# A change to a kernel

A Trainium2 kernel in raw Bass. Each change is traced through the code before it is run; then its result is given, and at the end why.

## The inputs

From the reference program:

~~~python
kernel_name = 'mk_early_fusion_d1_tok_img1024_r4_8b0485'
~~~

The reference program's inputs, by name, type and shape:

~~~text
x: float32 [4, 512, 256, 4]
txt: float32 [4, 512, 256]
L0_tok_weight: float32 [256, 4]
L0_tok_weighted_sum: float32 [256, 256]
L0_attn_Wq: float32 [256, 1024]
L0_attn_Wk: float32 [256, 1024]
L0_attn_Wv: float32 [256, 1024]
L0_attn_Wg: float32 [256, 1024]
L0_attn_bg: float32 [1024]
L0_attn_Wo: float32 [1024, 256]
L0_ffn_wqkv: float32 [2, 256, 1536]
L0_ffn_q_scale: float32 [2, 64]
L0_ffn_k_scale: float32 [2, 64]
L0_ffn_wo: float32 [2, 512, 256]
L0_ffn_ln_g: float32 [2, 256]
L0_ffn_ln_b: float32 [2, 256]
L0_ffn_w1: float32 [2, 256, 1364]
L0_ffn_b1: float32 [2, 1364]
L0_ffn_w2: float32 [2, 682, 256]
L0_ffn_b2: float32 [2, 256]
~~~

## The kernel

This version passes the check below. Parts that the changes do not touch are left out, as marked.

~~~python
import concourse.bass as bass
from concourse import mybir
from contextlib import ExitStack
F32 = mybir.dt.float32
F32R = mybir.dt.float32r
BF16 = mybir.dt.bfloat16
I32 = mybir.dt.int32
ALU = mybir.AluOpType
ACT = mybir.ActivationFunctionType
AX = mybir.AxisListType
P = 128
B, N, D = 4, 1024, 256
# ... lines 13 to 17 left out
HEADS, DH = 16, 64
INNER = HEADS * DH
PAIRS = HEADS // 2
LH = 8
LINNER = LH * DH
LPAIRS = LH // 2
# ... lines 24 to 31 left out
MASKED = -1.0e37
LOWEST = -3.0e38
RSQRT_SEED = float(0x5F3759DF)
ROPE_BASE = 10000.0
WINDOW = 128
class Memory:
# ... lines 38 to 47 left out
    def place(self, at, end, *wanted):
        out = []
        for name, shape, dt in wanted:
            size = 2 if dt == BF16 else 4
            for n in shape[1:]:
                size *= n
            out.append(self.nc.alloc_sbuf_tensor_at(name, shape, dt, offset=at))
            at += (size + 31) // 32 * 32
            assert at <= end, (name, at, end)
        return out, at
def f32(ap):
    return ap.bitcast(F32)
class Count:
    def __init__(self, sem, credit):
        self.sem, self.credit = sem, credit
    def after(self, n):
        return self.sem, self.credit + n
    def room(self, n, slots):
        return self.sem, self.credit + n + 1 - slots
class Chain:
    def __init__(self, eng, sem):
        self.eng, self.sem, self.base, self.n = eng, sem, 0, 0
# ... lines 70 to 73 left out
    def mark(self, ins):
        self.n += 1
        ins.then_inc(self.sem, 1)
    def wait(self):
        self.eng.wait_ge(self.sem, self.base + self.n)
# ... lines 79 to 84 left out
def rsqrt(nc, chain, out, tmp, val, steps=3):
    chain(nc.vector.tensor_scalar(out.bitcast(I32), val.bitcast(I32), -0.5, RSQRT_SEED, ALU.mult, ALU.add))
    for _ in range(steps):
# ... lines 88 to 92 left out
class Stats:
    def __init__(self, st, n, groups, mean, rstd, tmp, dev):
        self.st, self.n, self.groups, self.mean, self.rstd, self.tmp, self.dev = st, n, groups, mean, rstd, tmp, dev
# ... lines 96 to 98 left out
    def variance(self, nc, chain):
        n, g = self.n, self.groups
        v = self.st.rearrange("p n (g k) -> p n g k", k=3)
        mean, rstd, tmp, dev = self.mean, self.rstd, self.tmp, self.dev
# ... lines 103 to 113 left out
def tok_phase(nc, s, mem, K, A):
    ps = K.ps
    NC = DP * KC
    JT = NIMG // P
    (xin, xth, xtl), _ = mem.place(mem.x, mem.const,
                                   ("tok_x", [P, JT, D * DP], F32),
                                   ("tok_xT_hi", [P, 2, NC, P], F32R),
                                   ("tok_xT_lo", [P, 2, NC, P], F32R))
    (wh, wl, ws, wrow), _ = mem.place(mem.tail, mem.end,
                                      ("tok_w_hi", [P, NC, D], F32R), ("tok_w_lo", [P, NC, D], F32R),
                                      ("tok_ws", [P, KC, D], F32), ("tok_wrow", [P, D * DP], F32))
    (wraw, bgrest, bgpart), _ = mem.place(mem.wb, mem.wa, ("tok_w_raw", [P, NC, D], F32),
                                          ("tok_bias_rest", [3, INNER], F32), ("tok_bias_part", [3, INNER], BF16))
    assert B == 4 and JT >= KC, "one of the four weight matrices of the attention is split a batch"
    x_t = A.x.rearrange("b (j p) i d -> b j p (i d)", p=P)
    with nc.Block() as block:
        @block.sync
        def _(sp):
            sp.dma_start(K.ident[:], A.ident).then_inc(s.ident.sem, 16)
# ... lines 133 to 135 left out
            with sp.Fori(0, B) as b:
# ... lines 137 to 140 left out
                sp.dma_start(K.H[:, bass.ds(TB * b + JT, TB - JT), :], A.txt.rearrange("b (j p) c -> p (b j) c", p=P)
                             [:, bass.ds((TB - JT) * b, TB - JT), :]).then_inc(s.txt_in.sem, 16)
            sp.wait_ge(*s.txt_in.after(16 * B))
        @block.scalar
        def _(act):
# ... lines 146 to 148 left out
            for d in range(DP):
                act.wait_ge(*s.tok_wraw.after(d + 1))
                w = slice(d * KC, (d + 1) * KC)
                nc.scalar.activation(wh[:, w], wraw[:, w], ACT.Copy).then_inc(s.tok_whi.sem, 1)
            def take(b, j):
                act.wait_ge(*s.tok_mm.after(JT * b + j + 1))
                nc.scalar.activation(K.H[:, bass.ds(TB * b + j, 1), :], ps[:, 4 + j % 2:5 + j % 2, 0:D],
                                     ACT.Copy).then_inc(s.tok_h.sem, 1)
            with act.Fori(0, B) as b:
                for j in range(JT):
                    act.wait_ge(*s.tok_mm.room(JT * b + j, 2))
                    for half in range(2):
                        act.wait_ge(*s.tok_xt.after(2 * (JT * b + j) + half + 1))
                        nc.scalar.activation(xth[:, j % 2, 4 * half:4 * half + 4, :].rearrange("p c t -> p (c t)"),
                                             ps[:, 2 * (j % 2) + half, :], ACT.Copy).then_inc(s.tok_hi.sem, 1)
                    if j:
                        take(b, j - 1)
                    if j >= JT - KC:
                        c = j - (JT - KC)
                        act.wait_ge(*s.attn_w.after(16 * len(K.attn_raw)))
                        nc.scalar.activation(K.attn_wh[:, bass.ds(b, 1), c], K.attn_wraw[:, bass.ds(b, 1), c],
                                             ACT.Copy).then_inc(s.attn_whi.sem, 1)
                take(b, JT - 1)
        @block.vector
        def _(dve):
# ... lines 174 to 176 left out
            dve.wait_ge(*s.ident.after(16))
# ... lines 178 to 197 left out
            for d in range(DP):
                dve.wait_ge(*s.tok_whi.after(d + 1))
                w = slice(d * KC, (d + 1) * KC)
                nc.vector.tensor_tensor(wl[:, w], wraw[:, w], f32(wh[:, w]), ALU.subtract).then_inc(s.tok_wlo.sem, 1)
            with dve.Fori(0, B) as b:
                for j in range(JT):
                    for half in range(2):
                        dve.wait_ge(*s.tok_hi.after(2 * (JT * b + j) + half + 1))
                        nc.vector.tensor_tensor(
# ... lines 207 to 209 left out
                            ALU.subtract).then_inc(s.tok_lo.sem, 1)
# ... lines 211 to 217 left out
        def _(pe):
            pe.wait_ge(*s.ident.after(16))
# ... lines 220 to 249 left out
def attention_phase(nc, s, mem, K, A):
    ps = K.ps
    H = K.H
# ... lines 253 to 259 left out
    (xth, xtl, th, og), _ = mem.place(
        mem.x, mem.const, ("attn_xT_hi", [P, KC, N], F32R), ("attn_xT_lo", [P, KC, N], F32R),
        ("attn_tanh", [P, 2, INNER], F32), ("attn_out", [P, 2, INNER], F32))
    (ks, vs, kv, oth, otl), _ = mem.place(
        mem.wb, mem.wa, ("attn_k", [P, 2, INNER], F32), ("attn_v", [P, 2, PAIRS, VC], F32),
        ("attn_kv", [P, PAIRS, OC], F32), ("attn_oT_hi", [P, PAIRS, P], F32R),
        ("attn_oT_lo", [P, PAIRS, P], F32R))
    (qt, ex, xn, o1, ones, mean, rs, tmp, dev, st, z, zd), _ = mem.place(
        mem.tail, mem.end, ("attn_qT", [P, PAIRS, 2 * P], F32), ("attn_exp", [P, 2, 512], F32),
        ("attn_xn", [P, 2, D], F32), ("attn_o1", [P, 2, 384], F32),
        ("attn_ones", [3, P], BF16), ("attn_mean", [P, TB], F32), ("attn_rstd", [P, TB], F32),
        ("attn_tmp", [P, TB], F32), ("attn_dev", [P, TB, 2], F32), ("attn_stats", [P, TB, 6], F32),
        ("attn_z", [P, 6], F32), ("attn_den", [P, 6], F32))
# ... lines 273 to 278 left out
    with nc.Block() as block:
        @block.sync
        def _(sp):
# ... lines 282 to 287 left out
        def _(pool):
# ... lines 289 to 293 left out
            nc.gpsimd.tensor_tensor(wol[:], woraw[:], f32(woh[:]), ALU.subtract).then_inc(s.attn_wo_lo.sem, 1)
        @block.scalar
        def _(act):
            nc.scalar.activation(woh[:], woraw[:], ACT.Copy).then_inc(s.attn_wo_hi.sem, 1)
            def xt_hi(t_bank, tile, hi_n, full_n):
                act.wait_ge(*s.attn_t_full.after(full_n + 1))
                nc.scalar.activation(xth[:, :, tile * P:(tile + 1) * P],
                                     ps[:, t_bank, 0:D].rearrange("p (c t) -> p c t", c=KC),
                                     ACT.Copy).then_inc(s.attn_t_hi.sem, 1)
# ... lines 303 to 314 left out
            def ot_hi(b, u, which):
                act.wait_ge(*s.attn_t_full.after(t_fill(b, u, 2) if which else t_fill(b, u, -3)))
                for half in range(2):
                    k = 3 * which + half
                    act.wait_ge(*s.attn_t_full.after(t_fill(b, u, k) + 1))
                    nc.scalar.activation(oth[:, 4 * half:4 * half + 4, :].rearrange("p c t -> p (c t)"),
                                         ps[:, 6 + k % 2], ACT.Copy).then_inc(s.attn_t_hi.sem, 1)
            def value(b, j, half):
                act.wait_ge(*s.attn_kv_mm.room(TB * b + j, 2))
                act.wait_ge(*s.attn_b_full.after(AB * b + 2 * j + half + 1))
                nc.scalar.activation(vs[:, j % 2, 4 * half:4 * half + 4, 0:P],
                                     ps[:, 2 + half].rearrange("p (m c) -> p m c", m=4),
                                     ACT.Copy).then_inc(s.attn_b_done.sem, 1)
# ... lines 328 to 361 left out
        def _(dve):
# ... lines 363 to 366 left out
            def normalise(tile, j):
                nc.vector.tensor_scalar(xn[:, j % 2], H[:, tile, :], mean[:, j:j + 1], rs[:, j:j + 1],
                                        ALU.subtract, ALU.mult).then_inc(s.attn_xn.sem, 1)
            def xt_lo(t_bank, tile, hi_n):
                dve.wait_ge(*s.attn_t_hi.after(hi_n + 1))
                cols = slice(tile * P, (tile + 1) * P)
                nc.vector.tensor_tensor(xtl[:, :, cols], ps[:, t_bank, 0:D].rearrange("p (c t) -> p c t", c=KC),
                                        f32(xth[:, :, cols]), ALU.subtract).then_inc(s.attn_t_done.sem, 1)
# ... lines 375 to 385 left out
            def feature(n, at, dst):
# ... lines 387 to 391 left out
                nc.vector.scalar_tensor_tensor(dst, src, 0.0, e, ALU.max, ALU.add).then_inc(s.attn_feat.sem, 1)
            def ot_lo(b, u, which):
                for half in range(2):
                    dve.wait_ge(*s.attn_t_hi.after(t_hi(b, u, 2 * which + half) + 1))
                    m = slice(4 * half, 4 * half + 4)
                    nc.vector.tensor_tensor(otl[:, m, :].rearrange("p c t -> p (c t)"), ps[:, 6 + (3 * which + half) % 2],
                                            f32(oth[:, m, :].rearrange("p c t -> p (c t)")),
                                            ALU.subtract).then_inc(s.attn_t_done.sem, 1)
            def residual(b, u, which):
                dve.wait_ge(*s.attn_t_full.after(t_fill(b, u, 3 * which + 2) + 1))
                tile = H[:, bass.ds(TB * b + 2 * u - 2 + which, 1), :]
                nc.vector.tensor_tensor(tile, ps[:, 6 + which % 2:7 + which % 2, 0:D], tile,
                                        ALU.add).then_inc(s.attn_t_done.sem, 1)
            def gated(b, n, *groups):
                for g in groups:
# ... lines 407 to 418 left out
                    nc.vector.scalar_tensor_tensor(og[:, n % 2, m0 * P:m1 * P], th[:, n % 2, m0 * P:m1 * P], 1.0,
                                                   o1[:, g % 2, 0:w * P], ALU.add, ALU.mult).then_inc(s.attn_o.sem, 1)
# ... lines 421 to 482 left out
        def _(pe):
            def xt(bank, xn_n, slot, fill_n):
# ... lines 485 to 557 left out
            for j in range(TB):
                xt(6 + j % 2, j, j % 2, j)
# ... lines 560 to 564 left out
            with pe.Fori(0, B) as b:
# ... lines 566 to 574 left out
                for u in range(TB // 2 + 1):
# ... lines 576 to 606 left out
                    if u:
                        for w in range(2):
                            xt(6 + w, TB * (b + 1) + 2 * u - 2 + w, w, t_fill(b, u, 6 + w))
                    if u < TB // 2:
                        outputs(b, u, 1, 2)
def wait(eng, count, n):
    if not isinstance(n, int) or n > 0:
        eng.wait_ge(*count.after(n))
def local_phase(nc, s, mem, K, A, layer):
    ps, X, H = K.ps, K.X, K.H
    wh, wl, woh, wol = K.qkv_h, K.qkv_l, K.wo_h, K.wo_l
    LW = KC * 3 * LINNER + LPAIRS * D
# ... lines 619 to 646 stand in the diff
            rebase and rebase(None)
            step(n, n % 2, True, n >= 1, n >= 2, n >= 3)
        with eng.Fori(2, T // 2) as p:
            rebase and rebase(p - 2)
            piece and piece(p - 2)
            for r in range(2):
                step(2 * p + r, r, True, True, True, True)
# ... lines 654 to 656 left out
    with nc.Block() as block:
        @block.sync
        def _(sp):
            sp.dma_start(flags[:], A.flags).then_inc(s.const_in.sem, 16)
# ... lines 661 to 663 left out
            for dst, src in ((cos[:], A.rope_cos), (sin[:], A.rope_sin), (prev[:], A.mask_prev),
                             (mask_o[:, P:2 * P], A.mask_cur), (mask_e[:, 0:P], A.mask_cur),
                             (mask_o[:, 0:P], A.mask_prev), (negs[:], A.negs),
                             (qks[:, 0, :], A.ffn_q_scale[layer:layer + 1].to_broadcast([P, DH])),
                             (qks[:, 1, :], A.ffn_k_scale[layer:layer + 1].to_broadcast([P, DH]))):
                sp.dma_start(dst, src).then_inc(s.const_in.sem, 16)
# ... lines 670 to 672 left out
            with sp.Fori(0, T // 2) as p:
                for r in range(2):
                    sp.wait_ge(*s.y_done.after(2 * p + r + 1))
                    sp.wait_ge(*K.rows_stored[r].after(16 * (layer * T // 2 + p)))
                    sp.dma_start(A.scratch[bass.ds((2 * p + r) * P + 1, P), :].rearrange("(o p) c -> p o c", o=1),
                                 X[:, bass.ds(2 * p + r, 1), P:D]).then_inc(K.rows_stored[r].sem, 16)
            sp.wait_ge(*K.mlp_in.after(16 * len(K.mlp_loads(layer)) * (layer + 1)))
        @block.gpsimd
# ... lines 681 to 699 stand in the diff
                pool.wait_ge(*s.rnorm.after(t + 1))
# ... lines 701 to 716 stand in the diff
                tile = bass.ds(t, 1)
                if layer == 0:
                    return nc.scalar.activation(dst, H[:, tile], ACT.Identity, bias=nmr[:, tile], scale=rs[:, tile])
                return nc.scalar.activation(dst, X[:, tile], ACT.Copy)
            def x_copy(t, r):
                normalise(xc[:, r:r + 1], t).then_inc(s.x_copied.sem, 1)
            def x_hi(t, r):
                wait(act, s.x_t, t + 1)
                nc.scalar.activation(xt[:, r, 0, :].rearrange("p (c w) -> p c w", w=XW)[:, :, 0:P],
                                     ps[:, XT, 0:D].rearrange("p (c w) -> p c w", c=KC),
                                     ACT.Copy).then_inc(s.x_hi.sem, 1)
            def exps(t, pair):
                wait(act, s.masked, 4 * t + pair + 1)
                if pair == 0:
                    wait(act, s.inverted, t)
                for e in range(2):
                    h = 2 * pair + e
                    v = pm[:, pair, e * 2 * P:(e + 1) * 2 * P]
                    last = nc.scalar.activation(v, v, ACT.Exp, bias=nb[:, h:h + 1], scale=-1.0,
                                                accum_out=rsum[:, h:h + 1])
                last.then_inc(s.exped.sem, 1)
            def probs_out(t, pair):
                wait(act, s.p_t, 4 * t + pair + 1)
# ... lines 740 to 748 stand in the diff
                    nc.scalar.activation(vv[:, r], ps[:, V], ACT.Copy).then_inc(s.v_done.sem, 1)
                if a:
                    wait(act, s.qk_full, n + 1)
                    wait(act, s.sq_summed, n)
                    nc.scalar.activation(sq[:], ps[:, QK:QK + 2], ACT.Square).then_inc(s.squared.sem, 1)
                if b:
                    for k, dst in enumerate((qt[:], kt[:, 1 - r])):
                        wait(act, s.qk_t, 2 * (n - 1) + k + 1)
                        nc.scalar.activation(dst.rearrange("p m t -> p (m t)"), ps[:, TQ + k],
                                             ACT.Copy).then_inc(s.qk_done.sem, 1)
                if c:
                    for pair in range(LPAIRS):
                        probs_out(n - 2, pair)
                if a:
                    x_hi(n + 1, 1 - r)
# ... lines 764 to 773 stand in the diff
            def ffn_piece(k):
                act.wait_ge(*K.mlp_in.after(16 * len(K.mlp_loads(layer)) * (layer + 1)))
                piece = bass.ds((FW // SPLITS) * k, FW // SPLITS)
                nc.scalar.activation(K.w_h[:, piece], K.w_raw[:, piece], ACT.Copy).then_inc(s.ffn_hi.sem, 1)
            if layer == 0:
                act.wait_ge(*s.stats.after(1))
            x_copy(0, 0)
            x_copy(1, 1)
            if layer == 0:
                act.wait_ge(*K.local_in.after(16 * len(K.local_loads(layer))))
                for piece in PIECES:
                    nc.scalar.activation(K.local_h[:, piece], K.local_raw[:, piece], ACT.Copy).then_inc(s.w_hi.sem, 1)
# ... lines 786 to 788 left out
        def _(dve):
            chain = Chain(dve, s.dve.sem)
            if layer == 0:
                Stats(K.h_stats[:], T, 2, mean[:], rs[:], tmp32[:], dev[:]).finish(nc, chain)
                nc.vector.scalar_tensor_tensor(nmr[:], mean[:], -1.0, rs[:], ALU.mult,
                                               ALU.mult).then_inc(s.stats.sem, 1)
            def x_lo(t, r):
# ... lines 796 to 801 stand in the diff
            def score(t, h, mask):
                pair, e = h // 2, h % 2
                bank, at = (QK if pair < 2 else TQ) + e, pair % 2 * 2 * P
                last = nc.vector.tensor_tensor_reduce(
                    pm[:, pair, e * 2 * P:(e + 1) * 2 * P], ps[:, bank, at:at + 2 * P],
                    mask[:], -8.0, -LOWEST, ALU.add, ALU.min, nb[:, h:h + 1])
                if e:
# ... lines 809 to 837 stand in the diff
                    wait(dve, s.qk_t, 2 * n)
                    w = bass.ds(n % TB, 1)
                    q = ps[:, QK:QK + 2].rearrange("p a (h d) -> p a h d", d=DH)
                    cw = cos[:, w].rearrange("p o a d -> p a o d").to_broadcast([P, 2, LH, DH])
                    nc.vector.tensor_tensor(t1[:].rearrange("p a (h d) -> p a h d", d=DH), q, cw, ALU.mult)
                    t2v = t2[:].rearrange("p a (h d) -> p a h d", d=DH)
                    for e in range(2):
                        here, there = slice(e * HF, (e + 1) * HF), slice((1 - e) * HF, (2 - e) * HF)
                        sw = sin[:, w, :, here].rearrange("p o a d -> p a o d").to_broadcast([P, 2, LH, HF])
                        last = nc.vector.tensor_tensor(t2v[:, :, :, here], q[:, :, :, there], sw, ALU.mult)
                    last.then_inc(s.turned.sem, 1)
                if d:
                    wait(dve, s.y_full, n - 2)
                    if layer == 0:
                        wait(dve, s.x_kept, n - 2)
# ... lines 853 to 883 stand in the diff
                    nc.vector.tensor_tensor(K.local_l[:, piece], K.local_raw[:, piece], f32(K.local_h[:, piece]),
                                            ALU.subtract).then_inc(s.w_lo.sem, 1)
# ... lines 886 to 891 stand in the diff
                                               qks[:, :, (1 - e) * HF:(2 - e) * HF].unsqueeze(1)
# ... lines 893 to 899 stand in the diff
                    chain.rebase(chain.base + chain.n)
                    return
                if before is None:
                    before = chain.base + chain.n
                else:
                    assert chain.n == PER_PAIR, (chain.n, PER_PAIR)
                chain.rebase(before + PER_PAIR * p)
            schedule(dve, step, rebase)
        @block.tensor
        def _(pe):
            def x_t(t, r):
                wait(pe, s.x_copied, t + 1)
                for c in range(KC):
                    last = nc.tensor.transpose(ps[:, XT, c * P:(c + 1) * P],
                                               xc[:, r, c * P:(c + 1) * P], K.ident[:])
                last.then_inc(s.x_t.sem, 1)
            def project(r, w, bank):
                cols = slice(w * LINNER, (w + 1) * LINNER)
                for c in range(KC):
                    at = XW * c - c
                    last = matmul3(nc, ps[:, bank], xt[:, r, 0, at:at + P], xt[:, r, 1, at:at + P],
                                   wh[:, c, cols], wl[:, c, cols], c == 0, c == KC - 1)
                return last
            def score(half):
                bank = QK if half == 0 else TQ
                for pair in (2 * half, 2 * half + 1):
                    for e in range(2):
                        rows, at = slice(e * DH, (e + 1) * DH), pair % 2 * 2 * P
                        last = nc.tensor.matmul(ps[:, bank + e, at:at + 2 * P], qt[rows, pair, :],
# ... lines 929 to 935 stand in the diff
                last.then_inc(s.p_t.sem, 1)
            def values():
                for pair in range(LPAIRS):
                    for w in range(2):
                        for e in range(2):
                            h = 2 * pair + e
                            last = nc.tensor.matmul(ps[e * DH:(e + 1) * DH, OT, pair * P:(pair + 1) * P],
                                                    vv[:, w, h * DH:(h + 1) * DH],
# ... lines 944 to 955 stand in the diff
                if a:
                    wait(pe, s.turned, n)
                    wait(pe, s.masked, 4 * (n - 1) - 2)
                    project(r, 0, QK)
                    project(r, 1, QK + 1).then_inc(s.qk_full.sem, 1)
                if b:
                    wait(pe, s.rotated, n)
                    wait(pe, s.masked, 4 * (n - 1))
                    for k in range(2):
                        for m in range(LPAIRS):
# ... lines 966 to 975 stand in the diff
                        cols = slice(m * P, (m + 1) * P)
                        last = matmul3(nc, ps[:, OT, 0:D], oth[:, cols], otl[:, cols], woh[:, m, :], wol[:, m, :],
# ... lines 978 to 997 stand in the diff
                        wait(pe, s.turned, n + 1)
                    score(0)
# ... lines 1000 to 1005 stand in the diff
            if layer == 0:
                pe.wait_ge(*s.w_lo.after(len(PIECES)))
            schedule(pe, step)
def mlp_phase(nc, s, mem, K, A, layer, last_layer):
    ps, X = K.ps, K.X
    w1h, w1l, w2h, w2l = K.w1_h, K.w1_l, K.w2_h, K.w2_l
# ... lines 1012 to 1015 left out
    n = f"m{layer}_"
    (sh, hn, hf, nh, nl, gl, uf, uh, ul, xb, st, mean, rs, tmp, dev), _ = mem.place(
        K.mlp_end, mem.end, (n + "shifted", [P, 2, G, P], F32), (n + "hn", [P, G, D], F32),
# ... lines 1019 to 1021 left out
        (n + "mean", [P, G], F32), (n + "rstd", [P, G], F32), (n + "tmp", [P, G], F32), (n + "dev", [P, G, 4], F32))
# ... lines 1023 to 1029 left out
    with nc.Block() as block:
        @block.sync
        def _(sp):
# ... lines 1033 to 1036 left out
            with sp.Fori(0, NG // 2) as p:
                for r in range(2):
# ... lines 1039 to 1043 left out
                    sp.dma_start(sh[:, 1 - r], A.scratch[bass.ds((g + 1) % NG * GT, GT), :]
                                 .rearrange("(j p) c -> p j c", p=P)).then_inc(s.sh_in[1 - r].sem, 16)
            if last_layer:
                out = A.out.rearrange("b (j p) c -> p (b j) c", p=P)
                with sp.Fori(0, NG // 2) as p:
                    for r in range(2):
                        sp.wait_ge(*s.y_done.after(G * (2 * p + r) + G))
                        sp.dma_start(out[:, bass.ds(G * (2 * p + r), G), :], X[:, bass.ds(G * (2 * p + r), G), :]
# ... lines 1052 to 1059 left out
        def _(pool):
            with pool.Fori(0, NG) as g:
                if not last_layer:
                    pool.wait_ge(*s.local_hi.after(g + 1))
                    piece = bass.ds(K.local_piece * g, K.local_piece)
                    nc.gpsimd.tensor_tensor(K.local_l[:, piece], K.local_raw[:, piece], f32(K.local_h[:, piece]),
                                            ALU.subtract)
                tiles = bass.ds(G * g, G)
                pool.wait_ge(*s.y_done.room(G * g + G - 1, G))
                nc.gpsimd.tensor_tensor(xb[:], X[:, tiles], K.b2[:, layer].unsqueeze(1).to_broadcast([P, G, D]),
                                        ALU.add).then_inc(s.based.sem, 1)
                if last_layer:
                    pool.wait_ge(*s.based.after(2 * g + 1))
                    nc.gpsimd.tensor_tensor(xb[:], xb[:], K.H[:, tiles], ALU.add).then_inc(s.based.sem, 1)
        @block.scalar
        def _(act):
            def hidden_hi(c, at):
                act.wait_ge(*s.u.after(at + 1))
                act.wait_ge(*s.w2_done.room(at, 2))
                nc.scalar.activation(uh[rest(c), c % 2], uf[rest(c), c % 2], ACT.Copy).then_inc(s.u_hi.sem, 1)
            def normed_hi(r, count):
                for c in range(KC):
                    act.wait_ge(*s.hf.after(KC * count + c + 1))
                    nc.scalar.activation(nh[:, r, c], hf[:, c], ACT.Copy).then_inc(s.n_hi.sem, 1)
            def group(g, r):
                for c in range(C):
# ... lines 1086 to 1095 left out
                    if c == 2 and not last_layer:
                        act.wait_ge(*K.local_in.after(16 * len(K.local_loads(layer)) * (layer + 2)))
                        piece = bass.ds(K.local_piece * g, K.local_piece)
                        nc.scalar.activation(K.local_h[:, piece], K.local_raw[:, piece],
                                             ACT.Copy).then_inc(s.local_hi.sem, 1)
# ... lines 1101 to 1105 left out
        def _(dve):
# ... lines 1107 to 1118 left out
            def normalise(g, r):
                first = G * (g % NG)
                for j in range(G):
                    nc.vector.tensor_scalar(hn[:, j:j + 1, 0:P], X[:, bass.ds(first + j, 1), 0:P], mean[:, j:j + 1],
                                            rs[:, j:j + 1], ALU.subtract, ALU.mult)
                    last = nc.vector.tensor_scalar(hn[:, j, P:D], sh[:, r, j], mean[:, j:j + 1], rs[:, j:j + 1],
                                                   ALU.subtract, ALU.mult)
                last.then_inc(s.normed.sem, 1)
            def scaled(count):
                for c in range(KC):
                    dve.wait_ge(*s.n_t.after(KC * count + c + 1))
                    nc.vector.tensor_scalar(hf[:, c], ps[:, 6 + c], K.lg[:, layer, c:c + 1], K.lb[:, layer, c:c + 1],
                                            ALU.mult, ALU.add).then_inc(s.hf.sem, 1)
            def normed_lo(r, count):
                for c in range(KC):
                    dve.wait_ge(*s.n_hi.after(KC * count + c + 1))
                    nc.vector.tensor_tensor(nl[:, r, c], hf[:, c], f32(nh[:, r, c]), ALU.subtract).then_inc(s.n_lo.sem, 1)
            def hidden(c, at, between=None):
                bank, rows, col = 2 * (c % 2), rest(c), c if c < HC else 2 * HC
                dve.wait_ge(*s.gelu.after(at + 1))
                nc.vector.scalar_tensor_tensor(uf[rows, c % 2], ps[rows, bank], K.b1[rows, layer, col:col + 1],
                                               gl[rows, c % 2], ALU.add, ALU.mult).then_inc(s.u.sem, 1)
                between and between()
                dve.wait_ge(*s.u_hi.after(at + 1))
                nc.vector.tensor_tensor(ul[rows, c % 2], uf[rows, c % 2], f32(uh[rows, c % 2]),
                                        ALU.subtract).then_inc(s.u_lo.sem, 1)
            def residual(g):
                dve.wait_ge(*s.w2_done.after(C * (g + 1)))
                dve.wait_ge(*s.based.after((2 if last_layer else 1) * (g + 1)))
                for j in range(G):
                    nc.vector.tensor_tensor(X[:, bass.ds(G * g + j, 1)], ps[:, 4 + j // 2:5 + j // 2, j % 2 * D:(j % 2 + 1) * D],
                                            xb[:, j:j + 1], ALU.add).then_inc(s.y_done.sem, 1)
# ... lines 1151 to 1184 left out
        def _(pe):
# ... lines 1186 to 1229 left out
class TokCounts:
    def __init__(self, count):
        self.ident = count("ident")
# ... lines 1233 to 1270 left out
class LocalCounts:
    def __init__(self, count, first):
# ... lines 1273 to 1279 left out
        self.const_in = count("const_in")
# ... lines 1281 to 1283 left out
        self.rnorm = count("rnorm")
        self.rotated = count("rotated")
        self.set = count("set")
        self.ffn_hi = count("ffn_hi")
        self.x_t = count("x_t")
        self.x_hi = count("x_hi")
# ... lines 1290 to 1299 stand in the diff
        self.squared = count("squared")
        self.v_full = count("v_full")
        self.o_full = count("o_full")
        self.v_done = count("v_done")
        self.qk_done = count("qk_done")
        self.dve = count("dve")
        self.x_copied = count("x_copied")
        self.x_done = count("x_done")
        self.scored = count("scored")
# ... lines 1309 to 1315 stand in the diff
        self.y_done = count("y_done", 4)
        self.based = count("based")
        self.local_hi = count("local_hi")
        self.u = count("u", 2)
        self.w2_done = count("w2_done", 2)
        self.u_hi = count("u_hi")
# ... lines 1322 to 1333 left out
class Arrays:
    def __init__(self, aps, out, scratch):
# ... lines 1336 to 1352 left out
        self.flags = aps["flags"]
        self.ident = aps["ident"]
        self.mask_cur = aps["mask_cur"]
        self.mask_prev = aps["mask_prev"]
        self.negs = aps["negs"]
# ... lines 1358 to 1363 left out
def build(nc, names, aps, out):
    mem = Memory(nc)
    ctx = ExitStack()
    with ctx:
        credited = []
        def count(name, credit=0):
            c = Count(ctx.enter_context(nc.semaphore("s_" + name)), credit)
            if credit:
                credited.append(c)
            return c
        K = Kept()
        tok_s, attention_s = TokCounts(count), AttentionCounts(count)
        local_s = [LocalCounts(lambda name, credit=0: count(f"l{layer}_{name}", credit), layer == 0) for layer in range(2)]
        mlp_s = [MlpCounts(lambda name, credit=0: count(f"m{layer}_{name}", credit)) for layer in range(2)]
        A = Arrays(dict(zip(names, aps)), out,
                   nc.dram_tensor("shifted", [N * B + 1, P], F32, kind="Internal").ap())
        K.ps = ctx.enter_context(nc.psum_tensor("ps", [P, 8, 512], F32))
        (K.H, K.X), _ = mem.place(mem.h, mem.const, ("h", [P, T, D], F32), ("x", [P, T, D], F32))
        (K.ident, K.b1, K.b2, K.lg, K.lb, K.zrow, K.attn_bgrows, K.h_stats), _ = mem.place(
            mem.const, mem.wb, ("ident", [P, P], F32),
# ... lines 1384 to 1387 left out
        (K.attn_wh, K.attn_wl, K.attn_woh, K.attn_wol), _ = mem.place(
            mem.wa, mem.tail, ("attn_w_hi", [P, 4, KC, INNER], F32R), ("attn_w_lo", [P, 4, KC, INNER], F32R),
            ("attn_wo_hi", [P, PAIRS, D], F32R), ("attn_wo_lo", [P, PAIRS, D], F32R))
        (K.attn_wraw,), at = mem.place(mem.wa + 4 * KC * INNER * 4, mem.tail, ("attn_w_raw", [P, 4, KC, INNER], F32))
        (K.attn_woraw,), _ = mem.place(at + PAIRS * D * 4, mem.tail, ("attn_wo_raw", [P, PAIRS, D], F32))
        K.attn_raw = [(K.attn_wraw[:, n], w.rearrange("(c p) n -> p c n", p=P))
                      for n, w in enumerate((A.attn_Wq, A.attn_Wk, A.attn_Wv, A.attn_Wg))]
        K.attn_raw.append((K.attn_woraw[:], A.attn_Wo.rearrange("(m p) n -> p m n", p=P)))
        K.attn_bias = A.attn_bg.rearrange("(a n) -> a n", a=1).to_broadcast([3, INNER])
        F = HC * P
        K.ffn_consts = [(K.b2[:], A.ffn_b2.rearrange("(a l) n -> a l n", a=1).to_broadcast([P, 2, D]))]
        for layer in range(2):
# ... lines 1400 to 1408 left out
        (K.local_h, K.local_l), _ = mem.place(mem.wb, mem.wa, ("local_w_hi", [P, LW], F32R), ("local_w_lo", [P, LW], F32R))
        (K.local_raw,), _ = mem.place(mem.wb + LW * 4, mem.wa, ("local_w_raw", [P, LW], F32))
        K.qkv_h, K.qkv_l, K.qkv_raw = (w[:, 0:QW].rearrange("p (c n) -> p c n", c=KC)
                                       for w in (K.local_h, K.local_l, K.local_raw))
        K.wo_h, K.wo_l, K.wo_raw = (w[:, QW:LW].rearrange("p (m n) -> p m n", n=D)
                                    for w in (K.local_h, K.local_l, K.local_raw))
        K.local_piece = LW // (T // 4)
        (K.w_h, K.w_l), K.mlp_end = mem.place(mem.wa, mem.tail, ("ffn_w_hi", [P, FW], F32R), ("ffn_w_lo", [P, FW], F32R))
        (K.w_raw,), _ = mem.place(mem.wa + FW * 4, mem.tail, ("ffn_w_raw", [P, FW], F32))
# ... lines 1418 to 1421 left out
        K.w1_h, K.w1_l, K.w1_raw = w1_of(K.w_h), w1_of(K.w_l), w1_of(K.w_raw)
        K.w2_h, K.w2_l, K.w2_raw = w2_of(K.w_h), w2_of(K.w_l), w2_of(K.w_raw)
# ... lines 1424 to 1434 left out
        K.local_loads, K.mlp_loads = local_loads, mlp_loads
        K.local_in, K.mlp_in = count("local_in"), count("mlp_in")
        K.rows_stored = [count(f"rows_stored{r}", 16) for r in range(2)]
        with nc.Block() as block:
            @block.gpsimd
            def _(pool):
# ... lines 1441 to 1444 left out
        for layer in range(2):
            local_phase(nc, local_s[layer], mem, K, A, layer)
            mlp_phase(nc, mlp_s[layer], mem, K, A, layer, layer == 1)
def arrays(inputs):
# ... lines 1449 to 1460 left out
    cos = np.stack([both(c * scale, c * scale), both(c / scale, c / scale)], 1)
    sin = np.stack([both(-sn * scale, sn * scale), both(-sn / scale, sn / scale)], 1)
# ... lines 1463 to 1468 left out
    out["flags"] = np.tile(np.where(first, 0.0, 1.0).astype(np.float32), (P, 1))
    out["negs"] = np.tile(np.where(first, MASKED, 0.0).astype(np.float32), (P, 1))
# ... lines 1471 to 1483 left out
~~~

## The check

Each version is built for the chip and then run in the instruction-level simulator with its race detector on. The run must end, and the outputs must be finite and agree with the reference within bounds. A version can fail by a data race, a semaphore race, a deadlock, NaN or inf, wrong values, a read of memory that it has not written, or a refusal by the build. The simulator fills memory that was never written with NaN and refuses most reads of bytes that still belong to an earlier tile.

## Change 1, to the kernel above

~~~diff
--- before.py
+++ after.py
@@ -619,28 +619,28 @@
     PIECES = [slice(i, i + LW // 4) for i in range(0, LW, LW // 4)]
     XW = P + 2
     HF = DH // 2
-    (idle, one, xc, xt, sq, t1, t2, qt, kt, vv, pm, pt, on, spread, oth, otl, cos, sin, mask_e, mask_o, prev, flags, negs, qks,
-     ss, rn, tmp, nb, rsum, rinv, mean, rs, nmr, tmp32, dev), _ = mem.place(
+    (idle, xc, xt, sq, t1, t2, qt, kt, vv, pm, pt, oth, otl, cos, sin, mask_e, mask_o, prev, flags, negs, qks,
+     ss, ssc, rn, tmp, nb, rsum, rinv, mean, rs, nmr, tmp32, dev), _ = mem.place(
         K.mlp_end, mem.end,
-        (f"l{layer}_idle", [P, 1], F32), (f"l{layer}_one", [P, 1], F32), (f"l{layer}_x", [P, 2, D], F32),
+        (f"l{layer}_idle", [P, 1], F32), (f"l{layer}_x", [P, 2, D], F32),
         (f"l{layer}_xT", [P, 2, 2, 2 * XW], F32R), (f"l{layer}_sq", [P, 2, LINNER], F32),
         (f"l{layer}_t1", [P, 2, LINNER], F32), (f"l{layer}_t2", [P, 2, LINNER], F32),
         (f"l{layer}_qT", [P, LPAIRS, P], F32),
         (f"l{layer}_kT", [P, 2, LPAIRS, P], F32), (f"l{layer}_v", [P, 2, LINNER], F32),
         (f"l{layer}_probs", [P, LPAIRS, 4 * P], F32), (f"l{layer}_probsT", [P, LPAIRS, 4 * P], F32),
-        (f"l{layer}_oT", [P, LINNER], F32), (f"l{layer}_spread", [P, LINNER], F32), (f"l{layer}_oT_hi", [P, LINNER], F32R),
+        (f"l{layer}_oT_hi", [P, LINNER], F32R),
         (f"l{layer}_oT_lo", [P, LINNER], F32R), (f"l{layer}_cos", [P, TB, 2, DH], F32),
         (f"l{layer}_sin", [P, TB, 2, DH], F32), (f"l{layer}_mask_even", [P, 2 * P], F32),
         (f"l{layer}_mask_odd", [P, 2 * P], F32), (f"l{layer}_mask_prev", [P, P], F32),
         (f"l{layer}_flags", [P, T // 2], F32), (f"l{layer}_negs", [P, T // 2], F32),
-        (f"l{layer}_qkscale", [P, 2, DH], F32), (f"l{layer}_ss", [P, 2 * LH], F32),
+        (f"l{layer}_qkscale", [P, 2, DH], F32), (f"l{layer}_ss", [P, 2 * LH, 2], F32), (f"l{layer}_ss_kept", [P, 2 * LH], F32),
         (f"l{layer}_rnorm", [P, 2 * LH], F32), (f"l{layer}_tmp", [P, 2 * LH], F32),
         (f"l{layer}_negmax", [P, LH], F32), (f"l{layer}_rowsum", [P, LH], F32),
         (f"l{layer}_rowinv", [P, LH], F32), (f"l{layer}_mean", [P, T], F32),
         (f"l{layer}_rstd", [P, T], F32), (f"l{layer}_shift", [P, T], F32),
         (f"l{layer}_tmp32", [P, T], F32), (f"l{layer}_dev", [P, T, 2], F32))
     QK, V, TQ, OT = 0, 2, 3, 7
-    XT, RB = 5, 6
+    XT = 5
     PT = (5, 6, 5, 6)
     def schedule(eng, step, rebase=None, piece=None):
         for n in range(4):
@@ -681,19 +681,25 @@
         def _(pool):
             nc.gpsimd.memset(K.w1_raw[:, :, 2 * HC * P + HR:2 * HC * P + GR], 0.0)
             nc.gpsimd.memset(K.w_raw[:, KC * W1C + HC * D:FW], 0.0).then_inc(s.padded.sem, 1)
-            nc.gpsimd.memset(one[:], 1.0)
+            nc.gpsimd.memset(ss[:], 1e-24)
             nc.gpsimd.memset(kt[:, 1], 0.0)
             nc.gpsimd.memset(vv[:, 1], 0.0)
             nc.gpsimd.memset(xt[:, 1].bitcast(F32), 0.0).then_inc(s.set.sem, 1)
-            def spread_out(t):
-                wait(pool, s.r_t, t)
+            def normalise(t, r):
                 pool.wait_ge(*s.inverted.after(t + 1))
-                wide = rinv[:].unsqueeze(2).to_broadcast([P, LH, DH])
-                nc.gpsimd.tensor_tensor(spread[:].rearrange("p (h d) -> p h d", d=DH), wide,
-                                        one[:].unsqueeze(2).to_broadcast([P, LH, DH]), ALU.mult).then_inc(s.spread.sem, 1)
-            def window(t, late=True):
+                for pair in range(LPAIRS):
+                    v = pm[:, pair].rearrange("p (e k) -> p e k", e=2)
+                    nc.gpsimd.tensor_tensor(v, v, rinv[:, 2 * pair:2 * pair + 2].unsqueeze(2).to_broadcast([P, 2, 2 * P]),
+                                            ALU.mult).then_inc(s.scaled.sem, 1)
+            def even_mask(t):
+                wait(pool, s.masked, 4 * (t - 1))
+                nc.gpsimd.tensor_tensor(mask_e[:, P:2 * P], prev[:], negs[:, bass.ds(t // 2, 1)].to_broadcast([P, P]),
+                                        ALU.add).then_inc(s.mask_set.sem, 1)
+            def window(t, r, late=True):
                 if late:
-                    spread_out(t - 2)
+                    normalise(t - 2, r)
+                if r == 1:
+                    even_mask(t - 1)
                 pool.wait_ge(*s.turned.after(t + 1))
                 nc.gpsimd.tensor_tensor(t1[:], t1[:], t2[:], ALU.add).then_inc(s.summed.sem, 1)
                 pool.wait_ge(*s.summed.after(t + 1))
@@ -701,16 +707,17 @@
                 r = t1[:].rearrange("p a (h d) -> p (a h) d", d=DH)
                 nc.gpsimd.tensor_tensor(r, r, rn[:].unsqueeze(2).to_broadcast([P, 2 * LH, DH]),
                                         ALU.mult).then_inc(s.rotated.sem, 1)
+            pool.wait_ge(*s.const_in.after(160))
             for t in range(4):
-                window(t, t >= 2)
+                window(t, t % 2, t >= 2)
             with pool.Fori(2, T // 2) as p:
-                window(2 * p)
+                window(2 * p, 0)
                 pool.wait_ge(*s.ffn_hi.after(p - 1))
                 piece = bass.ds((FW // SPLITS) * (p - 2), FW // SPLITS)
                 nc.gpsimd.tensor_tensor(K.w_l[:, piece], K.w_raw[:, piece], f32(K.w_h[:, piece]), ALU.subtract)
-                window(2 * p + 1)
+                window(2 * p + 1, 1)
             for t in (T - 2, T - 1):
-                spread_out(t)
+                normalise(t, t % 2)
         @block.scalar
         def _(act):
             def normalise(dst, t):
@@ -740,9 +747,8 @@
                 nc.scalar.activation(pt[:, pair], ps[:, PT[pair]], ACT.Copy).then_inc(s.p_done.sem, 1)
             def step(n, r, a, b, c, d):
                 if d:
-                    wait(act, s.o_norm, n - 2)
-                    wait(act, s.y_full, n - 3)
-                    nc.scalar.activation(oth[:], on[:], ACT.Copy).then_inc(s.o_hi.sem, 1)
+                    wait(act, s.o_full, n - 2)
+                    nc.scalar.activation(oth[:], ps[:, OT], ACT.Copy).then_inc(s.o_hi.sem, 1)
                 if c:
                     wait(act, s.v_full, n - 1)
                     wait(act, s.o_full, n - 2)
@@ -764,10 +770,6 @@
                     x_copy((n + 2) % T, r)
                     if layer == 0:
                         normalise(X[:, bass.ds(n, 1)], n).then_inc(s.x_kept.sem, 1)
-                if c:
-                    wait(act, s.r_t, n - 1)
-                    wait(act, s.o_done, n - 2)
-                    nc.scalar.activation(on[:], ps[:, RB], ACT.Copy).then_inc(s.r_out.sem, 1)
                 if b:
                     for pair in range(LPAIRS):
                         exps(n - 1, pair)
@@ -796,6 +798,7 @@
                 wait(dve, s.x_hi, t + 1)
                 hi, lo = (xt[:, r, k, :].rearrange("p (c w) -> p c w", w=XW)[:, :, 0:P] for k in (0, 1))
                 nc.vector.tensor_tensor(lo, ps[:, XT, 0:D].rearrange("p (c w) -> p c w", c=KC), f32(hi), ALU.subtract)
+            def x_edge(t, r):
                 flag = 1.0 if r else flags[:, bass.ds(t // 2 % (T // 2), 1)]
                 nc.vector.tensor_scalar(xt[:, r, :, XW - 1:XW], f32(xt[:, 1 - r, :, 2 * XW - 3:2 * XW - 2]), flag, None,
                                         ALU.mult).then_inc(s.x_done.sem, 1)
@@ -809,29 +812,26 @@
                     last.then_inc(s.masked.sem, 1)
             def rnorm(k):
                 if k == 0:
-                    return nc.vector.tensor_scalar(ss[:], ss[:], 1e-24, None, ALU.max)
+                    return nc.vector.tensor_reduce(ssc[:], ss[:], AX.X, ALU.max)
                 if k == 1:
-                    return nc.vector.tensor_scalar(rn[:].bitcast(I32), ss[:].bitcast(I32), -0.5, RSQRT_SEED,
+                    return nc.vector.tensor_scalar(rn[:].bitcast(I32), ssc[:].bitcast(I32), -0.5, RSQRT_SEED,
                                                    ALU.mult, ALU.add)
                 if k % 3 == 2:
                     return nc.vector.tensor_tensor(tmp[:], rn[:], rn[:], ALU.mult)
                 if k % 3 == 0:
-                    return nc.vector.scalar_tensor_tensor(tmp[:], tmp[:], -0.5, ss[:], ALU.mult, ALU.mult)
+                    return nc.vector.scalar_tensor_tensor(tmp[:], tmp[:], -0.5, ssc[:], ALU.mult, ALU.mult)
                 return nc.vector.scalar_tensor_tensor(rn[:], tmp[:], 1.5, rn[:], ALU.add, ALU.mult)
             LAST = 10
             def step(n, r, a, b, c, d):
                 mask = mask_o if r == 0 else mask_e
-                if b and r == 1:
-                    chain(nc.vector.tensor_scalar(mask_e[:, P:2 * P], prev[:], negs[:, bass.ds((n - 1) // 2, 1)], None,
-                                                  ALU.add))
                 if c:
                     wait(dve, s.exped, 4 * (n - 1))
-                    wait(dve, s.spread, n - 2)
+                    wait(dve, s.scaled, 4 * (n - 2))
                     nc.vector.reciprocal(rinv[:], rsum[:]).then_inc(s.inverted.sem, 1)
                 if d:
                     wait(dve, s.o_hi, n - 2)
                     wait(dve, s.y_full, n - 3)
-                    nc.vector.tensor_tensor(otl[:], on[:], f32(oth[:]), ALU.subtract).then_inc(s.o_done.sem, 1)
+                    nc.vector.tensor_tensor(otl[:], ps[:, OT], f32(oth[:]), ALU.subtract).then_inc(s.o_done.sem, 1)
                 if a:
                     wait(dve, s.squared, n + 1)
                     wait(dve, s.summed, n)
@@ -853,31 +853,35 @@
                     tile = X[:, bass.ds(n - 3, 1), :]
                     nc.vector.tensor_tensor(tile, ps[:, OT:OT + 1, 0:D], tile, ALU.add).then_inc(s.y_done.sem, 1)
                 if a:
-                    nc.vector.tensor_reduce(ss[:], sq[:].rearrange("p a (h d) -> p (a h) d", d=DH), AX.X,
+                    nc.vector.tensor_reduce(ss[:, :, 0], sq[:].rearrange("p a (h d) -> p (a h) d", d=DH), AX.X,
                                             ALU.add).then_inc(s.sq_summed.sem, 1)
-                    wait(dve, s.sq_summed, n + 1)
-                    chain(rnorm(0))
-                    wait(dve, s.rotated, n)
-                    chain(rnorm(1))
-                    chain.mark(rnorm(2))
                     x_lo(n + 1, 1 - r)
+                k = 0
                 for h in range(LH):
                     if b:
+                        if h == 0 and r == 1:
+                            wait(dve, s.mask_set, (n + 1) // 2)
                         if h % 4 == 0:
                             wait(dve, s.masked, 4 * (n - 1) + h // 2)
                             wait(dve, s.scored, 2 * (n - 1) + h // 4 + 1)
                             nc.vector.memset(idle[:], 0.0)
                         score(n - 1, h, mask)
-                    if a:
-                        chain.wait()
-                        if 3 + h < LAST:
-                            chain.mark(rnorm(3 + h))
-                        else:
-                            rnorm(LAST).then_inc(s.rnorm.sem, 1)
-                if c:
-                    wait(dve, s.o_full, n - 1)
-                    wait(dve, s.r_out, n - 1)
-                    nc.vector.tensor_tensor(on[:], ps[:, OT], on[:], ALU.mult).then_inc(s.o_norm.sem, 1)
+                    if a and h == 1:
+                        x_edge(n + 1, 1 - r)
+                    if a and h >= 2:
+                        for _ in range(2):
+                            if k == 0:
+                                wait(dve, s.sq_summed, n + 1)
+                            if k == 1:
+                                wait(dve, s.rotated, n)
+                            if k:
+                                chain.wait()
+                            if k < LAST:
+                                chain.mark(rnorm(k))
+                            elif k == LAST:
+                                rnorm(LAST).then_inc(s.rnorm.sem, 1)
+                                break
+                            k += 1
             if layer == 0:
                 for k, piece in enumerate(PIECES):
                     dve.wait_ge(*s.w_hi.after(k + 1))
@@ -886,6 +890,7 @@
             dve.wait_ge(*s.set.after(1))
             dve.wait_ge(*s.const_in.after(160))
             x_lo(0, 0)
+            x_edge(0, 0)
             nc.vector.tensor_tensor(cos[:], cos[:], qks[:].unsqueeze(1).to_broadcast([P, TB, 2, DH]), ALU.mult)
             for e in range(2):
                 last = nc.vector.tensor_tensor(sin[:, :, :, e * HF:(e + 1) * HF], sin[:, :, :, e * HF:(e + 1) * HF],
@@ -893,7 +898,7 @@
                                                .to_broadcast([P, TB, 2, HF]), ALU.mult)
             chain(last)
             before = None
-            PER_PAIR = 1 + 2 * LAST
+            PER_PAIR = 2 * LAST
             def rebase(p):
                 nonlocal before
                 if p is None:
@@ -929,7 +934,7 @@
                                                 kt[rows, :, pair, :], start=True, stop=True)
                 last.then_inc(s.scored.sem, 1)
             def probs_t(t, pair):
-                wait(pe, s.exped, 4 * t + pair + 1)
+                wait(pe, s.scaled, 4 * t + pair + 1)
                 for k in range(4):
                     last = nc.tensor.transpose(ps[:, PT[pair], k * P:(k + 1) * P],
                                                pm[:, pair, k * P:(k + 1) * P], K.ident[:])
@@ -944,12 +949,6 @@
                                                     pt[:, pair, (2 * e + w) * P:(2 * e + w + 1) * P],
                                                     start=(w == 0), stop=(w == 1))
                 last.then_inc(s.o_full.sem, 1)
-            def inverses():
-                for pair in range(LPAIRS):
-                    last = nc.tensor.transpose(ps[:, RB, pair * P:(pair + 1) * P],
-                                               spread[:, pair * P:(pair + 1) * P],
-                                               K.ident[:])
-                last.then_inc(s.r_t.sem, 1)
             def step(n, r, a, b, c, d):
                 if a or b:
                     wait(pe, s.x_done, n + 1)
@@ -966,10 +965,6 @@
                             last = nc.tensor.transpose(ps[:, TQ + k, m * P:(m + 1) * P], t1[:, k, m * P:(m + 1) * P],
                                                        K.ident[:])
                         last.then_inc(s.qk_t.sem, 1)
-                if c:
-                    probs_t(n - 2, 0)
-                    wait(pe, s.r_out, n - 2)
-                    probs_t(n - 2, 1)
                 if d:
                     wait(pe, s.o_done, n - 2)
                     for m in range(LPAIRS):
@@ -978,20 +973,21 @@
                                        m == 0, m == LPAIRS - 1)
                     last.then_inc(s.y_full.sem, 1)
                 if c:
+                    wait(pe, s.x_done, n + 1)
+                    probs_t(n - 2, 0)
+                    wait(pe, s.p_done, 4 * (n - 2))
+                    probs_t(n - 2, 1)
+                if b:
+                    wait(pe, s.v_done, n - 1)
+                    project(1 - r, 2, V).then_inc(s.v_full.sem, 1)
+                if c:
                     for pair in (2, 3):
                         wait(pe, s.p_done, 4 * (n - 2) + pair - 1)
                         probs_t(n - 2, pair)
-                if b:
-                    wait(pe, s.v_done, n - 1)
-                    project(1 - r, 2, V).then_inc(s.v_full.sem, 1)
                 if a:
                     if c:
                         wait(pe, s.p_done, 4 * (n - 2) + 3)
                     x_t(n + 1, 1 - r)
-                if c:
-                    wait(pe, s.spread, n - 1)
-                    wait(pe, s.p_done, 4 * (n - 1))
-                    inverses()
                 if b:
                     wait(pe, s.qk_done, 2 * n)
                     if a:
@@ -1000,6 +996,7 @@
                     score(1)
                 if c:
                     wait(pe, s.v_done, n - 1)
+                    wait(pe, s.p_done, 4 * (n - 1))
                     wait(pe, s.y_done, n - 2)
                     values()
             x_t(0, 0)
@@ -1290,10 +1287,9 @@
         self.exped = count("exped")
         self.p_t = count("p_t")
         self.p_done = count("p_done")
-        self.r_t = count("r_t")
-        self.r_out = count("r_out")
-        self.spread = count("spread")
         self.inverted = count("inverted")
+        self.scaled = count("scaled")
+        self.mask_set = count("mask_set")
         self.sq_summed = count("sq_summed")
         self.o_hi = count("o_hi")
         self.qk_full = count("qk_full")
@@ -1309,7 +1305,6 @@
         self.masked = count("masked")
         self.o_done = count("o_done")
         self.y_full = count("y_full")
-        self.o_norm = count("o_norm")
 class MlpCounts:
     def __init__(self, count):
         self.normed = count("normed", 1)
~~~

### Trace

1. The hunks in order.
- Placement: drops `one`, `on`, `spread`; widens `ss` to `[P, 2 * LH, 2]`; adds `ssc`; drops bank name `RB` (6).
- Pool: memsets `ss` to 1e-24; `normalise` scales `pm` by `rinv` and counts `scaled`; `even_mask` writes half of `mask_e` and counts `mask_set`; a `const_in` wait is added.
- ACT: `oth` is now copied from `ps[:, OT]` after `o_full`; the `on` copy from `RB` goes.
- DVE `x_lo`: split into `x_lo` and `x_edge`, the latter counting `x_done`.
- DVE step: `rnorm(0)` becomes a reduce of `ss` into `ssc`; the reciprocal waits `scaled`; `otl` reads `OT`; the rnorm chain moves to h >= 2; `PER_PAIR` is `2 * LAST`; `x_edge(0, 0)` is added.
- PE: `probs_t` waits `scaled`; `inverses` goes; the order of y, `probs_t` and the V projection changes; new waits on `x_done` and `p_done`.
- Counts: `r_t`, `r_out`, `spread`, `o_norm` go; `scaled`, `mask_set` come.

2. Space. `on` and `spread` are 2048 bytes each and `one` takes 32. `ss` grows by 64 and `ssc` takes 64. The total falls, so no build refusal arises here.

3. Is `ss` fully written before it is read? Pool runs `nc.gpsimd.memset(ss[:], 1e-24)` before the memset of `xt` that increments `set`. DVE passes `s.set.after(1)` before its loop, then writes column 0 by `tensor_reduce(ss[:, :, 0], ...)`. `rnorm(0)` at k == 0 waits `sq_summed` n+1 and reduces [P, 16, 2] to [P, 16]. Column 1 supplies the old floor of 1e-24. This closes.

4. The rnorm chain. For h = 2..7 two slots each: k = 0,1; 2,3; 4,5; 6,7; 8,9; then 10, which breaks. Marks are k = 0..9, ten per step and 20 per pair, which equals `PER_PAIR = 2 * LAST`. k == 1 waits `rotated` n before `rn` is overwritten, so Pool has finished with the previous `rn`. Every k >= 1 passes `chain.wait()`, which covers `ssc`, `tmp` and `rn`. Closed.

5. Pool on `pm`. Does anything order the in-place scaling against ACT, PE and DVE? DVE step n waits `exped` 4(n-1) before the reciprocal of tile n-2; Pool waits `inverted` t+1, so the exponentials of tile t are done. PE waits `scaled` 4t+pair+1. DVE `score(n-1, ...)` overwrites `pm` only after `scored`, which PE raises in step n after all four `probs_t(n-2, ...)`; the tensor-engine page of the Trainium skill states that matmuls start and complete in program order. The next `rinv` write waits `scaled` 4(n-2), which is every earlier tile. The operands are fp32 in SBUF, so Pool may access them. Closed.

6. `even_mask`. At t = 1 it serves tile 0, with the `masked` wait skipped. At t = 3 it serves tile 2 after `masked` 4, so tile 0 has finished with `mask_e`. DVE waits `mask_set` (n+1)//2: 1 at n = 1, 2 at n = 3. At n = T-1 tile T-2 is served. `const_in` gets ten increments by 16, so Pool's 160 includes `prev` and `negs`. Closed.

7. The `OT` bank. ACT waits `o_full` n-2 and copies; DVE waits `o_hi` n-2 before its own read; PE waits `o_done` n-2 before y writes the bank. `values()` waits `y_done` n-2, so the residual of tile n-3 has read it. ACT and DVE reads are separated, so no collision. `oth` is rewritten after `o_full` from PE step n-1, which follows y of that step. Closed.

8. Banks 5 and 6. `probs_t(n-2, 0)` writes bank 5, last read by `x_lo(n)`; `x_done` n+1 counts the edge after it. `probs_t(n-2, 1)` writes bank 6 after `p_done` 4(n-2). Pairs 2 and 3 wait for copies 0 and 1 through `4 * (n - 2) + pair - 1`, and `x_t` waits copy 2. In a middle trip, n = 8, these are `p_done` 24, 25, 26 and 27. No open write remains.

9. `x_edge` after h = 1. It reads slot r, rewritten by ACT only after `x_t(n+2)` in PE step n+1, which follows `x_done` n+2. It writes slot 1-r after `x_hi(n+1)`, itself after PE's V projection from that slot. `score` at h = 0 waits `scored`, but PE reaches `score(0)` without needing this step's edge. No cycle appears in the steady state.

10. Does every `x_done` wait have an increment? The sole increment is in `x_edge`. One call is `x_edge(0, 0)`; the others are `if a and h == 1`, one for each step with a true. `schedule` gives a for n = 0..3, then `Fori(2, T // 2)` gives n = 4..T-1. That is T steps, so the final value is T+1. `self.x_done = count("x_done")` has no credit.

11. Which steps wait? The old `if a or b` wait reaches n = T at most, asking for T+1, which is met. The new line is `if c: wait(pe, s.x_done, n + 1)`. c handles tile n-2, and tile T-1 therefore needs n = T+1, where the wait asks for T+2.

12. Is a c step at n = T+1 certain, the three epilogue lines being left out? Pool ends with `for t in (T - 2, T - 1)` and its wait `inverted` t+1, so `inverted` must reach T. It rises only under c in the DVE step, first at n = 2, so the last is n = T+1. The old Pool code had the same final wait and ended. PE runs the same `schedule`. Also, no a can hold in the epilogue: an extra a step would project tile T, beyond the T tiles, and c at T+1 must come without one for the old counts such as `x_copied` to make sense. The old guard `a or b`, rather than c, matches this.

13. Consequence at n = T+1 on PE: `x_done` stands at T+1 and the wait wants T+2. PE stops before `probs_t(T-1, 0)`. The y outputs of the last tiles, `y_done`, and the phase's Block end depend on it, so layer 0 never finishes. `wait` skips only integers <= 0, so the wait is emitted.

14. Weighing: no earlier race, unwritten read or illegal operand was found in steps 2 to 9. The unsatisfiable `x_done` wait in the epilogue holds on every schedule. The forecast is a hang at the end of the first local layer.

Verdict before the run: it deadlocks (chance of passing: 4 in 100).

### Result

The version deadlocked.

~~~text
DeadlockException: Deadlock detected!
simulate(): machine quiescent with 10 timeline(s) still parked — deadlock:
  The program has branches, so an instruction said to be still to come may never run.
  Core 0: PE is stuck at I-5310 (EventSemaphore, just before kernel.py:939): s_l0_x_done (Sem172) is 33 and must be >= 34. Everything found on this core that adds to it has run; DVE I-4604 (TensorScalarPtr, kernel.py:803) is the last in program order.
  Core 0: ACT is stuck at I-4168 (Activation, kernel.py:747): s_l0_p_t (Sem157) is 124 and must be >= 125. PE I-5314 (Matmult, kernel.py:939) would add 1, but comes 4 instructions after I-5310, where PE is stuck; 3 more instructions would add to it.
  Core 0: PL is stuck at I-5379 (EventSemaphore, just after kernel.py:692): barrier_Pool_Activation_PE_DVE_SP_gather (Sem96) is 0 and must be >= 4. SP I-5376 (Drain, just before kernel.py:1030) would add 1, but comes 7 instructions after I-3685, where SP is stuck; 15 more instructions would add to it.
  Core 0: DVE is stuck at I-4702 (EventSemaphore, just before kernel.py:834): s_l0_o_hi (Sem163) is 31 and must be >= 32
~~~

## Trying a fix

Steps 11 to 13 found this: PE's `s_l0_x_done`, 33 against 34, is T+1 against T+2 at n = 33. A repair must keep bank 5 ordered without that count; the `if a or b` wait already does so through n = T, making the new `x_done` line removable.

~~~diff
--- before.py
+++ after.py
@@ -974,5 +974,4 @@
                     last.then_inc(s.y_full.sem, 1)
                 if c:
-                    wait(pe, s.x_done, n + 1)
                     probs_t(n - 2, 0)
                     wait(pe, s.p_done, 4 * (n - 2))
~~~

Through n = T the wait at the head of the PE step asks for the same count, so bank 5 stays ordered. At n = T+1 it was last written by pair 2 of the previous tile, whose copy `values()` awaited in step T through `p_done` 4(n-1). No count or space changes. The remaining risk is a fault in the epilogue or layer 1 that the deadlock hid; the later waits checked are reachable, so a pass is likely. Chance of passing: 90 in 100.

The patched version passed the check.

The patched version passed, so the epilogue completes and no race shows without the line; it was not run on a chip. The patch cures the fault: up to n = T the deleted wait repeated the one at the head of the step, so no order or part of the change is given up. That step T has b but no `x_t` rests on left-out epilogue lines, though b must hold there for tile T-1 to be scored, and the final count of 33 shows that no step after T-1 has a.

## Why change 1 failed

A wait is satisfiable only if the increments that do not depend on it bring the count to its value. Before the change, the `x_done` wait stood only under `if a or b`, so PE asked for it no later than the last step with b, while in the last c step bank 5 relied on `p_done`.

A chip would be harmed too: the debugging page of the Trainium skill counts unsatisfiable semaphore waits among the causes of hangs (not run).

The trace in hindsight. The forecast was right, and steps 10 to 13 decided it.

Step 13 is false in "The y outputs of the last tiles": in the changed PE step the d block precedes the c block, so at n = 33 the product for tile 30 is already issued, and only tile 31's is missing. DVE being parked in step 34 agrees.

Step 12 rested on the left-out epilogue lines and inferred n = T+1 from Pool's last `inverted` wait; the message settles that. Step 8 is false at n = 33 in "last read by `x_lo(n)`": no `x_lo(33)` exists, and bank 5 was last read by ACT's copy of pair 2 of tile 30, which the `p_done` wait before `values()` in step 32 orders. Its conclusion that no open write remains still stands. The patched version's pass supports the conclusions of steps 2 to 9 in the simulator.

To carry over. When a wait is moved or added under another stage's guard in a software pipeline, evaluate it at that stage's last step and compare the value with the total number of increments, since the producing stage may have ended earlier.
